# A change to a kernel

A Trainium2 kernel in Tile for eight cores. Each change is traced through the code before it is run; then its result is given, and at the end why.

## The inputs

From the reference program:

~~~python
kernel_name = 'mk_prb_d1_jaxref_r8_197b30'
_drawn_inputs = setup_float32
def setup_float32(seed: int=0):
    np.random.seed(seed)
    _w = jnp.asarray
    def _L0_attn_setup():
        import jax, jax.numpy as jnp
        import numpy as np
        import math
        HIDDEN = 128
        HEADS = 16
        HEAD_DIM = HIDDEN // HEADS
        key = jax.random.key(0)
        ks = jax.random.split(key, 7)
        B, S = (2, 256)
        scale = 1.0 / math.sqrt(HIDDEN)
        return {'x': jax.random.normal(ks[0], (B, S, HIDDEN), dtype=jnp.float32), 'Wq': jax.random.normal(ks[1], (HIDDEN, HIDDEN), dtype=jnp.float32) * scale, 'Wk': jax.random.normal(ks[2], (HIDDEN, HIDDEN), dtype=jnp.float32) * scale, 'Wv': jax.random.normal(ks[3], (HIDDEN, HIDDEN), dtype=jnp.float32) * scale, 'Wo': jax.random.normal(ks[4], (HIDDEN, HIDDEN), dtype=jnp.float32) * scale, 'quantum_phase': jax.random.normal(ks[5], (HEADS, HEAD_DIM), dtype=jnp.float32), 'quantum_amplitude': jnp.ones((HEADS, HEAD_DIM), dtype=jnp.float32)}
    _L0_attn_in = _L0_attn_setup()
    def _L0_ffn_setup():
        import jax, jax.numpy as jnp
        import numpy as np
        TOP_K = 2
        key = jax.random.key(0)
        k1, k2, k3, k4 = jax.random.split(key, 4)
        B, S, H, F, E = (2, 256, 128, 352, 8)
        hidden_states = jax.random.normal(k1, (B, S, H), dtype=jnp.float32)
        wqkv = jax.random.normal(k2, (3 * E, H), dtype=jnp.float32) * 0.02
        w1 = jax.random.normal(k3, (E, 2 * F, H), dtype=jnp.float32) * 0.02
        w2 = jax.random.normal(k4, (E, H, F), dtype=jnp.float32) * 0.02
        return {'hidden_states': hidden_states, 'wqkv': wqkv, 'w1': w1, 'w2': w2}
    _L0_ffn_in = _L0_ffn_setup()
    _d = {'L0_attn_x': _L0_attn_in['x'], 'L0_attn_Wq': _L0_attn_in['Wq'], 'L0_attn_Wk': _L0_attn_in['Wk'], 'L0_attn_Wv': _L0_attn_in['Wv'], 'L0_attn_Wo': _L0_attn_in['Wo'], 'L0_attn_quantum_phase': _L0_attn_in['quantum_phase'], 'L0_attn_quantum_amplitude': _L0_attn_in['quantum_amplitude'], 'L0_ffn_wqkv': _L0_ffn_in['wqkv'], 'L0_ffn_w1': _L0_ffn_in['w1'], 'L0_ffn_w2': _L0_ffn_in['w2']}
    _x0 = _d['L0_attn_x']
    _d['L0_attn_x'] = jax.random.normal(jax.random.fold_in(jax.random.key(0), 1), (1, 2048, 128), dtype=_x0.dtype)
    del _x0
    return _d
def setup_float32(seed=0):
    import zlib
    import numpy as np
    out = dict(_drawn_inputs(seed))
    spreads = {'L0_attn_quantum_amplitude': (1.0, 0.6)}
    factors = {'L0_attn_Wq': 3.564,
     'L0_attn_Wk': 3.18,
     'L0_attn_quantum_phase': 3.175,
     'L0_ffn_wqkv': 8.0,
     'L0_ffn_w1': 8.0,
     'L0_ffn_w2': 8.0}
    for name, (base, spread) in spreads.items():
        noise = np.random.default_rng([zlib.crc32(name.encode()), seed]).standard_normal(out[name].shape)
        drawn = base * np.exp(spread * noise) if base else spread * noise
        out[name] = jnp.asarray(drawn.astype(out[name].dtype))
    for name, factor in factors.items():
        out[name] = (out[name] * factor).astype(out[name].dtype)
    return out
def setup_inputs():
    return {k: jnp.asarray(v).astype(jnp.bfloat16) for k, v in setup_float32(0).items()}
~~~

## The kernel

This version passes the check below.

~~~python
import contextlib
import math
import numpy as np
import ml_dtypes
import concourse.bass as bass
import concourse.tile as tile
from concourse import mybir
F32 = mybir.dt.float32
F16 = mybir.dt.float16
BF = mybir.dt.bfloat16
I32 = mybir.dt.int32
OP = mybir.AluOpType
AF = mybir.ActivationFunctionType
AX = mybir.AxisListType
CORES = ("core_a", "core_b", "hbm")
ALL = [list(range(8))]
S = 2048
T = 16
OFF = 72.0
MS = 64.0
def input_shard_spec():
    return {
        "L0_attn_Wq": (None, CORES),
        "L0_attn_Wk": (None, CORES),
        "L0_attn_Wv": (None, CORES),
        "L0_attn_quantum_phase": (CORES, None),
        "L0_attn_quantum_amplitude": (CORES, None),
        "L0_ffn_w1": (CORES, None, None),
        "L0_ffn_w2": (CORES, None, None),
    }
NB, NP = 8, 8
def bc(ap, axis, n):
    a = ap.unsqueeze(axis)
    shape = list(a.shape)
    shape[axis] = n
    return a.to_broadcast(shape)
def kernel(tc: tile.TileContext, ins: dict, outs: list) -> None:
    nc = tc.nc
    x = ins["L0_attn_x"]
    out = outs[0]
    w1, w2, wqkv = ins["L0_ffn_w1"], ins["L0_ffn_w2"], ins["L0_ffn_wqkv"]
    Wo = ins["L0_attn_Wo"]
    tok = (np.arange(128)[:, None] * T + np.arange(T)[None, :]).astype(np.float64)
    ang = 2 * np.pi * tok / S
    sel_np = np.zeros((128, 36))
    for g in range(4):
        for d in range(9):
            sel_np[32 * g + d, 9 * (g % 2) + d] = 2.0 ** -14 if d < 8 else 1.0
            sel_np[32 * g + d, 18 + 9 * (g % 2) + d] = 1.0
    tri_np = np.broadcast_to(np.tril(np.ones((8, 8)), -1).reshape(1, 64), (128, 64))
    c32_np = np.concatenate([np.cos(ang), np.sin(ang), np.eye(128), tri_np], 1).astype(np.float32)
    sh = np.zeros((128, 128))
    sh[(np.arange(128) + 1) % 128, np.arange(128)] = 1.0
    c16_np = np.concatenate([
        np.eye(128).astype(ml_dtypes.bfloat16).view(np.uint16),
        (np.eye(128) - 1.0 / 128).astype(ml_dtypes.bfloat16).view(np.uint16),
        np.eye(128).astype(np.float16).view(np.uint16),
        sh.astype(np.float16).view(np.uint16),
        sel_np.astype(ml_dtypes.bfloat16).view(np.uint16)], 1).view(ml_dtypes.bfloat16)
    d32 = nc.inline_tensor(c32_np, name="c_f32")
    d16 = nc.inline_tensor(c16_np, name="c_b16")
    ET = mybir.EngineType
    with contextlib.ExitStack() as es:
        P = es.enter_context(tc.sbuf_pool(name="main", bufs=1))
        WK = es.enter_context(tc.sbuf_pool(name="work", bufs=2))
        PS = es.enter_context(tc.psum_pool(name="psS", bufs=2))
        PA = es.enter_context(tc.psum_pool(name="psA", bufs=1))
        PM = es.enter_context(tc.psum_pool(name="psM", bufs=1))
        PF = es.enter_context(tc.psum_pool(name="psF", bufs=2))
        es.enter_context(tc.manual_schedule(engines={ET.PE, ET.Activation, ET.DVE, ET.SP, ET.Pool}))
        def misc(shape, dt):
            return PM.tile(shape, dt, name="m", tag="m")
        def fbank(shape, dt):
            return PF.tile(shape, dt, name="f", tag="f")
        def warm(n, dst=None):
            if dst is None:
                dst = fbank([128, 512], F32)[:]
            while n > 0:
                w = min(n, 512)
                nc.tensor.matmul(dst[:, 0:w], lhsT=c16[:, 0:128], rhs=(xs[:, 0:4, :].rearrange("p t c -> p (t c)"))[:, 0:w], start=True, stop=True)
                n -= w
        acc = PA.tile([128, 2, 256], F32, name="acc")
        acc2 = acc[:].rearrange("p b c -> p (b c)")
        xs = P.tile([128, T, 128], BF, name="xs")
        xv = x.rearrange("o (p t) h -> (o p) t h", t=T)
        ph = P.tile([128, 16], BF, name="ph")
        am = P.tile([128, 16], BF, name="am")
        c16 = P.tile([128, 548], BF, name="c16")
        c32 = P.tile([128, 224], F32, name="c32")
        wn = P.tile([128, 3, 16], BF, name="wn")
        nc.scalar.dma_start(out=c16[:, 0:256], in_=d16[:, 0:256])
        nc.gpsimd.dma_start(out=ph[:], in_=ins["L0_attn_quantum_phase"].rearrange("h d -> (h d)").partition_broadcast(128))
        nc.scalar.dma_start(out=am[:], in_=ins["L0_attn_quantum_amplitude"].rearrange("h d -> (h d)").partition_broadcast(128))
        nc.scalar.preload_act_table(AF.Sin)
        for q in range(4):
            nc.sync.dma_start(out=xs[:, 4 * q:4 * q + 4, :], in_=xv[:, 4 * q:4 * q + 4, :])
        for i, n in enumerate(("q", "k", "v")):
            nc.gpsimd.dma_start(out=wn[:, i, :], in_=ins["L0_attn_W" + n][:, :])
        nc.sync.dma_start(out=c16[:, 256:548], in_=d16[:, 256:548])
        nc.sync.dma_start(out=c32[:], in_=d32[:])
        w1n = P.tile([88, 8, 128], BF, name="w1n")
        w2n = P.tile([128, 352], BF, name="w2n")
        nc.sync.dma_start(out=w1n[:], in_=w1[0, :, :].rearrange("(c p) h -> p c h", p=88))
        nc.sync.dma_start(out=w2n[:], in_=w2[0, :, :])
        wr = P.tile([24, 128], BF, name="wr")
        nc.sync.dma_start(out=wr[:], in_=wqkv[:, :])
        wo = P.tile([128, 128], BF, name="wo")
        nc.sync.dma_start(out=wo[:], in_=Wo[:, :])
        pid = nc.sync.partition_id()
        xo = P.tile([128, 2, 128], BF, name="xo")
        nc.sync.dma_start(out=xo[:], in_=xv[:, bass.ds(pid * 2, 2), :])
        idb, cmat, idh, shm = c16[:, 0:128], c16[:, 128:256], c16[:, 256:384].bitcast(F16), c16[:, 384:512].bitcast(F16)
        cs = c32[:, 0:32].rearrange("p (a t) -> p a t", a=2)
        sel, sel1 = c16[:, 512:530], c16[:, 530:548]
        idf, tri = c32[:, 32:160], c32[:, 160:224].rearrange("p (a b) -> p a b", a=8)
        KN = P.tile([128, T, 2, 32], F16, name="KN")
        QN = P.tile([128, T, 2, 2, 32], F16, name="QN")
        V = P.tile([128, T, 2, 32], F16, name="V")
        KS = P.tile([128, 2, 2, 32], F16, name="KS")
        WS = P.tile([128, 1088], BF, name="WS")
        U32 = mybir.dt.uint32
        flat = lambda t: t[:].rearrange("p t h d -> p (t h d)").bitcast(U32)
        nc.vector.memset(flat(KN), 0)
        nc.vector.memset(KN[:, :, :, 0:1], MS)
        nc.vector.memset(QN[:].rearrange("p t r h d -> p (t r h d)").bitcast(U32), 0)
        nc.vector.memset(KS[:].rearrange("p h g d -> p (h g d)").bitcast(U32), 0)
        avg = P.tile([128, 1], BF, name="avg")
        nc.gpsimd.memset(avg[:], 1.0 / 128)
        eps = P.tile([128, 1], F32, name="eps")
        nc.gpsimd.memset(eps[:], 1e-5)
        tix = P.tile([128, T, 2], I32, name="tix")
        nc.gpsimd.iota(tix[:], pattern=[[1, T], [0, 2]], base=0, channel_multiplier=0)
        nc.gpsimd.memset(flat(V), 0)
        nc.gpsimd.memset(V[:, :, :, 8:9], 2.0 ** -14)
        nc.gpsimd.memset(WS[96:128, 960:1088], 0.0)
        KB = P.tile([128, 2, T // 2, 128], F16, name="KB")
        nc.gpsimd.memset(KB[:].rearrange("p g j c -> p (g j c)").bitcast(U32), 0)
        KST = P.tile([128, 2, 128], F16, name="KST")
        nc.gpsimd.memset(KST[:].rearrange("p h c -> p (h c)").bitcast(U32), 0)
        mo = P.tile([128, 4, 16], F32, name="mo")
        RND = 1.5 * 2.0 ** 23
        nc.vector.tensor_scalar(mo[:, 0, :], ph[:], 1.0 / (2 * math.pi), 0.25, OP.mult, OP.add)
        nc.vector.tensor_scalar(mo[:, 1, :], mo[:, 0, :], RND, -RND, OP.add, OP.add)
        nc.vector.tensor_tensor(mo[:, 2, :], mo[:, 0, :], mo[:, 1, :], OP.subtract)
        nc.scalar.activation(mo[:, 3, :], mo[:, 2, :], AF.Sin, scale=6.283185)
        nc.scalar.preload_act_table(AF.Sqrt)
        xT = P.tile([128, T, 128], BF, name="xT")
        xc2 = P.tile([128, T, 128], BF, name="xc2")
        kz = KN[:].rearrange("p t h d -> p (t h d)")
        for _ in range(4):
            nc.tensor.matmul(acc2, lhsT=kz[:, 0:128], rhs=kz[:, 0:512], start=True, stop=True)
        def xq(q):
            pt = (misc if q == 2 else fbank)([128, 4, 128], BF)
            for t in range(4):
                nc.tensor.transpose(pt[:, t, :], xs[:, 4 * q + t, :], idb)
            nc.vector.tensor_copy(xT[:, 4 * q:4 * q + 4, :], pt[:])
        def center(q):
            c = acc2 if q == 2 else PS.tile([128, 512], F32, name="cq", tag="s")[:]
            nc.tensor.matmul(c, lhsT=cmat, rhs=xT[:, 4 * q:4 * q + 4, :].rearrange("p t c -> p (t c)"), start=True, stop=True)
            nc.scalar.activation(xc2[:, 4 * q:4 * q + 4, :].rearrange("p t c -> p (t c)"), c, AF.Square)
        mod2 = P.tile([128, 2, 16], F32, name="mod2")
        wc = P.tile([128, 48], F16, name="wc")
        pj = []
        def proj(u):
            pj.append(fbank([128, 8, 64], F32))
            for t in range(8):
                nc.tensor.matmul(pj[u][:, t, 0:48], lhsT=xT[:, 8 * u + t, :], rhs=wc[:], start=True, stop=True)
        xq(0)
        xq(1)
        xq(2)
        for i, c in enumerate((8.0 ** -0.25, 2.0 ** -0.5)):
            nc.vector.scalar_tensor_tensor(mod2[:, i, :], mo[:, 3, :], c, am[:], OP.mult, OP.mult)
        center(0)
        center(1)
        psw = misc([128, 3, 16], F32)
        nc.tensor.matmul(psw[:].rearrange("p a b -> p (a b)"), lhsT=cmat, rhs=wn[:].rearrange("p a b -> p (a b)"), start=True, stop=True)
        nc.vector.tensor_tensor(wc[:, 0:32].rearrange("p (a b) -> p a b", a=2), psw[:, 0:2, :], bc(mod2[:, 0, :], 1, 2), OP.mult)
        nc.vector.tensor_tensor(wc[:, 32:48], psw[:, 2, :], mod2[:, 1, :], OP.mult)
        xq(3)
        center(2)
        proj(0)
        center(3)
        proj(1)
        pvar = misc([128, T], F32)
        for t in range(T):
            nc.tensor.matmul(pvar[:, t:t + 1], lhsT=xc2[:, t, :], rhs=avg[:], start=True, stop=True)
        wt = PS.tile([128, 2, 1024], BF, name="wt", tag="s")
        for c in range(8):
            nc.tensor.transpose(wt[:, 0, 88 * c:88 * c + 88], w1n[:, c, :], idb[0:88, 0:88])
        for c in range(3):
            n = 96 if c == 2 else 128
            nc.tensor.transpose(wt[0:n, 1, 128 * c:128 * c + 128], w2n[:, 128 * c:128 * c + n], idb)
        warm(2560, acc2)
        n2 = P.tile([128, T, 2], F32, name="n2")
        nm = P.tile([128, 2], F32, name="nm")
        oh = P.tile([128, T, 2], F32, name="oh")
        sd = P.tile([128, T], F32, name="sd")
        rs = P.tile([128, T], F32, name="rs")
        ab = P.tile([128, 2, T], F32, name="ab")
        kv = P.tile([128, T, 32], F32, name="kv")
        ks = P.tile([128, T, 2, 8], F32, name="ks")
        kr = P.tile([128, 2, 8], F32, name="kr")
        oa = P.tile([128, 2, 2, T], F32, name="oa")
        ar = P.tile([128, 2, 2], F32, name="ar")
        for u in range(2):
            nc.vector.tensor_reduce(n2[:, 8 * u:8 * u + 8], pj[u][:, :, 16:32].rearrange("p t (h d) -> p t h d", h=2), AX.X, OP.max, apply_absolute_value=True)
        nc.vector.scalar_tensor_tensor(n2[:].bitcast(I32), n2[:].bitcast(I32), -16, tix[:], OP.bitwise_and, OP.bitwise_or)
        nc.vector.tensor_reduce(nm[:], n2[:].rearrange("p t h -> p h t"), AX.X, OP.max)
        for u in range(2):
            nc.scalar.copy(kv[:, 8 * u:8 * u + 8, :], pj[u][:, :, 16:48])
            if u == 0:
                nc.scalar.activation(sd[:], pvar[:], AF.Sqrt, bias=eps[:])
        nc.scalar.preload_act_table(AF.Exp)
        nc.vector.tensor_tensor(oh[:], n2[:], bc(nm[:], 1, T), OP.is_equal)
        nc.vector.reciprocal(rs[:], sd[:])
        for u in range(2):
            nc.vector.tensor_tensor(ks[:, 8 * u:8 * u + 8], pj[u][:, :, 16:32].rearrange("p t (h d) -> p t h d", h=2), bc(oh[:, 8 * u:8 * u + 8], 3, 8), OP.mult)
        nc.vector.tensor_tensor(ab[:], cs, bc(rs[:], 1, 2), OP.mult)
        def rot(dst, c0, t0, t1, cs=(0, 1)):
            for u in range(2):
                lo, hi = max(t0, 8 * u), min(t1, 8 * u + 8)
                for a in cs:
                    if lo < hi:
                        nc.vector.tensor_tensor(dst[:, lo:hi, :, 1 + 8 * a:9 + 8 * a],
                                                pj[u][:, lo - 8 * u:hi - 8 * u, c0:c0 + 16].rearrange("p t (h d) -> p t h d", h=2),
                                                bc(bc(ab[:, a, lo:hi], 2, 2), 3, 8), OP.mult)
        nc.vector.tensor_reduce(kr[:], ks[:].rearrange("p t h d -> p h d t"), AX.X, OP.add)
        nc.vector.tensor_tensor(oa[:], bc(ab[:], 1, 2), bc(oh[:].rearrange("p t h -> p h t"), 2, 2), OP.mult)
        rot(QN[:, :, 0], 0, 0, 4, (0,))
        nc.vector.tensor_reduce(ar[:], oa[:], AX.X, OP.add)
        rot(QN[:, :, 0], 0, 0, 4, (1,))
        KSd = KS[:].rearrange("p h g d -> p (h g d)")
        for h in range(2):
            nc.vector.tensor_tensor(KSd[:, 96 * h + 1:96 * h + 17].rearrange("p (a d) -> p a d", a=2), bc(kr[:, h], 1, 2), bc(ar[:, h], 2, 8), OP.mult)
        for a in range(2):
            nc.gpsimd.tensor_tensor(KN[:, :, :, 1 + 8 * a:9 + 8 * a], kv[:, :, 0:16].rearrange("p t (h d) -> p t h d", h=2), bc(bc(ab[:, a], 2, 2), 3, 8), OP.mult)
        vr = P.tile([128, T + 1, 16], F16, name="vr")
        nc.gpsimd.tensor_tensor(vr[:, 0:T, :], kv[:, :, 16:32], bc(rs[:], 2, 16), OP.mult)
        def qrep(t0, n):
            nc.vector.tensor_copy(QN[:, t0:t0 + n, 1], QN[:, t0:t0 + n, 0])
        def qxpose(dst, t0, n, eng):
            pt = misc([128, n, 128], F16)
            for t in range(n):
                src = QN[:, t0 + t] if isinstance(t0, int) else QN[:, bass.ds(t0 + t, 1)].rearrange("p o r h d -> p (o r) h d")
                nc.tensor.transpose(pt[:, t, :], src.rearrange("p r h d -> p (r h d)"), idh)
            eng(dst, pt[:])
        QT1, q2s = {}, {}
        def qt1(k):
            QT1[k] = WK.tile([128, 4, 128], F16, name="qt1", tag="qt1")
            qxpose(QT1[k][:], 4 * k, 4, nc.vector.tensor_copy)
        QT1[0] = WK.tile([128, 4, 128], F16, name="qt1", tag="qt1")
        qxpose(QT1[0][:, 0:2], 0, 2, nc.scalar.copy)
        WA = P.tile([128, 8, 1088], BF, name="WA")
        def share(dst, src, pat="R p f -> S p R f"):
            with tc.collective(replica_groups=ALL, shared_outs=[dst], sems=1) as cc:
                (recv,) = cc.sems
                inc = cc.remote_dma_broadcast_einops(dst, src, remote_sem=recv, repeat=pat)
                cc.wait_inc(recv, inc, acquire=[dst])
        kst = acc2[0:64, 0:128].bitcast(F16)
        for h in range(2):
            nc.tensor.transpose(kst[:, 128 * h:128 * h + 128], KS[:, h].rearrange("p g d -> p (g d)"), idh)
        nc.vector.tensor_copy(KST[0:64].rearrange("p h c -> p (h c)"), kst)
        qrep(0, 4)
        KT = P.tile([128, 8, 128], F16, name="KT")
        def ktmake():
            pt = PS.tile([128, 2, 8, 128], F16, name="ktp", tag="s")
            for j in range(8):
                nc.tensor.transpose(pt[:, j // 4, j % 4, :], KN[:, 2 * j:2 * j + 2, :, :].rearrange("p t h d -> p (t h d)"), idh)
            for j in range(2):
                nc.scalar.copy(KT[:, 4 * j:4 * j + 4, :], pt[:, j, 0:4, :])
        ktmake()
        def submax(b):
            ps = misc([128, 2, 2, 128], F32)
            for t in range(2):
                nc.tensor.matmul(ps[:, t].rearrange("p h c -> p (h c)"), lhsT=QT1[b // 2][:, 2 * (b % 2) + t, :], rhs=KST[:].rearrange("p h c -> p (h c)"), start=True, stop=True)
            sm = WK.tile([128, 2, 2], F32, name="sm", tag="sm")
            nc.vector.tensor_reduce(sm[:], ps[:], AX.X, OP.max)
            nc.vector.tensor_scalar(QN[:, 2 * b:2 * b + 2, :, :, 0], bc(sm[:], 2, 2), OFF, -1.0 / MS, OP.add, OP.mult)
        def q2make(b, n=2):
            q2 = WK.tile([128, 2 * n, 128], F16, name="qt2", tag=f"qt2{n}")
            qxpose(q2[:], 2 * b, 2 * n, nc.vector.tensor_copy)
            for j in range(n):
                q2s[b + j] = q2[:, 2 * j:2 * j + 2, :]
        nc.scalar.copy(WS[:, 0:704], wt[:, 0, 0:704])
        nc.scalar.copy(WS[:, 704:960], wt[:, 1, 0:256])
        nc.scalar.copy(WS[0:96, 960:1088], wt[0:96, 1, 256:384])
        submax(0)
        warm(2048, acc2)
        q2make(0, 1)
        warm(1024, acc2)
        psv = misc([128, 16], F32)
        nc.tensor.matmul(psv[:], lhsT=shm, rhs=vr[:, 0, :], start=True, stop=True)
        nc.vector.tensor_copy(vr[:, T, :], psv[:])
        for h in range(2):
            nc.gpsimd.tensor_tensor(V[:, :, h, 0:8], vr[:, 0:T, 8 * h:8 * h + 8], vr[:, 1:T + 1, 8 * h:8 * h + 8], OP.add)
        share(WA[:], WS[:])
        rot(QN[:, :, 0], 0, 4, 16)
        qrep(4, 12)
        for j, eng in ((4, nc.vector), (0, nc.gpsimd)):
            for g in range(2):
                eng.tensor_copy(KB[32 * g:32 * g + 32, g, j:j + 4, :], KT[32 * g:32 * g + 32, j:j + 4, :])
        wrT = P.tile([128, 24], F32, name="wrT")
        def wrmake():
            pt = misc([128, 24], BF)
            nc.tensor.transpose(pt[:], wr[:], idb[0:24, 0:24])
            nc.vector.tensor_copy(wrT[:], pt[:])
        xno = P.tile([128, 2, 128], F32, name="xno")
        xT32 = P.tile([128, 2, 128], F32, name="xT32")
        xTb = P.tile([128, 256], BF, name="xTb")
        mx = P.tile([128, 2, 24], F32, name="mx")
        pe = P.tile([128, 2, 8, 8], F32, name="pe")
        pm = P.tile([128, 2, 8], F32, name="pm")
        den = P.tile([128, 2, 8], F32, name="den")
        lg = P.tile([128, 2, 8], F32, name="lg")
        rk = P.tile([128, 2, 8, 8], F32, name="rk")
        rq = P.tile([128, 2, 8, 8], F32, name="rq")
        mk = P.tile([128, 2, 8], F32, name="mk")
        top = P.tile([128, 2], F32, name="top")
        cden = P.tile([128, 2], F32, name="cden")
        cw = P.tile([128, 2, 8], F32, name="cw")
        so = P.tile([128, 2, 6], F32, name="so")
        ma = P.tile([128, 2, 2], F32, name="ma")
        ro = P.tile([128, 2], F32, name="ro")
        mhalf = P.tile([128, 2], F32, name="mhalf")
        nc.gpsimd.memset(mhalf[:], -0.5)
        def own_st():
            for t in range(2):
                nc.vector.bn_stats(so[:, t, :], xo[:, t, :])
            for t in range(2):
                nc.vector.bn_aggr(ma[:, t, :], so[:, t, :])
            nc.gpsimd.tensor_scalar(ro[:], ma[:, :, 1], 1e-5, None, OP.add)
            nc.gpsimd.tensor_tensor(ro[:], ro[:], mhalf[:], OP.pow)
        def own_xn():
            for t in range(2):
                nc.vector.tensor_scalar(xno[:, t, :], xo[:, t, :], ma[:, t, 0:1], ro[:, t:t + 1], OP.subtract, OP.mult)
        def own_xT():
            pt = misc([128, 2, 128], F32)
            for t in range(2):
                nc.tensor.transpose(pt[:, t, :], xno[:, t, :], idf)
            nc.vector.tensor_copy(xT32[:], pt[:])
            nc.vector.tensor_copy(xTb[:], xT32[:].rearrange("p t c -> p (t c)"))
        def router1():
            pr = misc([128, 2, 24], F32)
            for t in range(2):
                nc.tensor.matmul(pr[:, t, :], lhsT=xT32[:, t, :], rhs=wrT[:], start=True, stop=True)
            nc.vector.tensor_copy(mx[:], pr[:])
            nc.gpsimd.tensor_tensor(pe[:], bc(mx[:, :, 0:8], 3, 8), bc(mx[:, :, 8:16], 2, 8), OP.mult)
        def router2():
            nc.vector.tensor_reduce(pm[:], pe[:], AX.X, OP.max)
            nc.gpsimd.tensor_tensor(pe[:], pe[:], bc(pm[:], 3, 8), OP.subtract)
        def router3():
            nc.scalar.activation(pe[:], pe[:], AF.Exp)
        def router4():
            nc.vector.tensor_reduce(den[:], pe[:], AX.X, OP.add)
            nc.vector.reciprocal(den[:], den[:])
            nc.gpsimd.tensor_tensor(pe[:], pe[:], bc(den[:], 3, 8), OP.mult)
            nc.gpsimd.tensor_tensor(pe[:], pe[:], bc(mx[:, :, 16:24], 2, 8), OP.mult)
        def router5():
            nc.vector.tensor_reduce(lg[:], pe[:], AX.X, OP.add)
            nc.vector.tensor_reduce(top[:], lg[:], AX.X, OP.max)
            nc.vector.tensor_tensor(rk[:], bc(lg[:], 2, 8), bc(lg[:], 3, 8), OP.is_equal)
            nc.gpsimd.tensor_tensor(rk[:], rk[:], bc(tri, 1, 2), OP.mult)
            nc.vector.tensor_tensor(rq[:], bc(lg[:], 2, 8), bc(lg[:], 3, 8), OP.is_gt)
            nc.gpsimd.tensor_tensor(rk[:], rk[:], rq[:], OP.add)
            nc.gpsimd.tensor_tensor(lg[:], lg[:], bc(top[:], 2, 8), OP.subtract)
        def router5b():
            nc.vector.tensor_reduce(mk[:], rk[:], AX.X, OP.add)
        def router6():
            nc.scalar.activation(lg[:], lg[:], AF.Exp)
        def router7():
            nc.vector.scalar_tensor_tensor(lg[:], mk[:], 2.0, lg[:], OP.is_lt, OP.mult)
            nc.vector.tensor_reduce(cden[:], lg[:], AX.X, OP.add)
            nc.vector.reciprocal(cden[:], cden[:])
            nc.vector.scalar_tensor_tensor(cw[:], lg[:], 0.5, bc(cden[:], 2, 8), OP.mult, OP.mult)
        evy = P.tile([128, 8, 2, 128], BF, name="evy")
        ysend = P.tile([128, 2, 128], BF, name="ysend")
        yacc = P.tile([128, 2, 128], F32, name="yacc")
        F = {}
        def h1(dst, e, off, n):
            nc.tensor.matmul(dst, lhsT=WA[:, e, off:off + n], rhs=xTb[:], start=True, stop=True)
        def f_pe1a(e):
            pa = fbank([128, 2, 256], F32)
            for c in range(2):
                h1(pa[:, c, :], e, 128 * c, 128)
            F[e] = dict(pa=pa)
        def f_pe1b(e):
            p2 = fbank([128, 2, 256], F32)
            h1(p2[0:96, 0, :], e, 256, 96)
            h1(p2[0:96, 1, :], e, 608, 96)
            F[e]["p2"] = p2
        def f_act1(e):
            f = F[e]
            f["th"] = WK.tile([128, 3, 256], F32, name="th", tag="th")
            nc.scalar.activation(f["th"][:, 0:2, :], f["pa"][:], AF.Tanh, scale=0.5)
        def f_act2(e):
            f = F[e]
            nc.scalar.activation(f["th"][0:96, 2, :], f["p2"][0:96, 0, :], AF.Tanh, scale=0.5)
        def f_dve1a(e):
            f = F[e]
            f["u"] = WK.tile([128, 3, 256], F32, name="u", tag="u")
            f["he"] = WK.tile([128, 3, 256], BF, name="he", tag="he")
            nc.vector.scalar_tensor_tensor(f["u"][:, 0:2, :], f["th"][:, 0:2, :], 1.0, f["pa"][:], OP.add, OP.mult)
        def f_dve1b(e):
            f = F[e]
            u, th, p2 = f["u"], f["th"], f["p2"]
            nc.vector.scalar_tensor_tensor(u[0:96, 2, :], th[0:96, 2, :], 1.0, p2[0:96, 0, :], OP.add, OP.mult)
            nc.vector.tensor_tensor(f["he"][0:96, 2, :], u[0:96, 2, :], p2[0:96, 1, :], OP.mult)
        def f_pe2(e):
            pg = fbank([128, 2, 256], F32)
            for c in range(2):
                h1(pg[:, c, :], e, 352 + 128 * c, 128)
            F[e]["pg"] = pg
        def f_dve2(e):
            f = F[e]
            nc.vector.tensor_tensor(f["he"][:, 0:2, :], f["u"][:, 0:2, :], f["pg"][:], OP.mult)
        def f_pe3(e):
            he = F[e]["he"]
            py = misc([128, 2, 128], F32)
            for t in range(2):
                for c in range(3):
                    n = 96 if c == 2 else 128
                    nc.tensor.matmul(py[:, t, :], lhsT=he[0:n, c, 128 * t:128 * t + 128], rhs=WA[0:n, e, 704 + 128 * c:832 + 128 * c], start=(c == 0), stop=(c == 2))
            F[e]["py"] = py
        def f_dve3(e):
            py = F[e]["py"]
            for t in range(2):
                dst = ysend if e == 7 else yacc
                src = xo if e == 0 else yacc
                nc.vector.scalar_tensor_tensor(dst[:, t, :], py[:, t, :], cw[:, t, e:e + 1], src[:, t, :], OP.mult, OP.add)
        def ffn_share():
            share(evy[:].rearrange("p r t c -> p r (t c)"), ysend[:].rearrange("p t c -> p (t c)"))
        NS = NB * NP
        P0 = 3
        pts, o = {}, {}
        fc = P.tile([128, T], BF, name="fc")
        ones = P.tile([128, 1], BF, name="ones")
        nc.gpsimd.memset(ones[:], 1.0)
        evs = [P.tile([128, 512], F16, name=f"ev{k}") for k in range(4)]
        def scores(i):
            b, k, par = i // NP, i % NP // 2, i % 2
            sc = PS.tile([128, 2, 2, 256], F32, name="sc", tag="s")
            for jj in range(2):
                for h in range(2):
                    g = 2 * par + h
                    a, r = (KT[32 * g:32 * g + 32], q2s[b][32 * g:32 * g + 32]) if par or i < 4 else (KB[:, g], q2s[b])
                    nc.tensor.matmul(sc[:, h, jj, :], lhsT=a[:, 2 * k + jj, :], rhs=r.rearrange("p t c -> p (t c)"), start=True, stop=True)
            return sc
        def expo(i, sc):
            pt = WK.tile([128, 2, 2, 256], BF, name="pt", tag="pt", bufs=6)
            nc.scalar.activation(pt[:], sc[:], AF.Exp)
            pts[i] = pt
        def pv2(i, last=NP // 2 - 1):
            b, k = i // NP, i % NP // 2
            for jj in range(2):
                for par in range(2):
                    for h in range(2):
                        g = 2 * par + h
                        nc.tensor.matmul(acc[32 * g:32 * g + 32, b % 2, :], lhsT=V[:, 2 * (2 * k + jj) + par, h, :], rhs=pts[i + par][:, h, jj, :], start=(k + jj == 0), stop=(k == last and jj == 1))
        def nat7():
            nat = misc([128, 2, 2, 9], F32)
            for t in range(2):
                nc.tensor.matmul(nat[:, t].rearrange("p h d -> p (h d)"), lhsT=o[7][0][:, 128 * t:128 * t + 128], rhs=sel1, start=(t == 0), stop=False)
            o[7].append(nat)
        def pvn(i):
            nat = o[7][1]
            k, par = i % NP // 2, i % 2
            for jj in range(2):
                for h in range(2):
                    for t in range(2):
                        nc.tensor.matmul(nat[:, t, h, :], lhsT=pts[i][:, h, jj, 128 * t:128 * t + 128], rhs=V[:, 2 * (2 * k + jj) + par, h, 0:9],
                                         start=False, stop=(jj + par + h + t == 4))
        def fin7():
            nat = o[7].pop()
            rl = P.tile([128, 2, 2], F32, name="rl7")
            on = P.tile([128, 2, 2, 8], F16, name="on7")
            nc.vector.reciprocal(rl[:], nat[:, :, :, 8])
            nc.vector.scalar_tensor_tensor(on[:], nat[:, :, :, 0:8], 2.0 ** -14, bc(rl[:], 3, 8), OP.mult, OP.mult)
            o[7].append(on)
        def fin1(b, n):
            oT = WK.tile([128, 256 * n], BF, name="oT", tag=f"oT{n}")
            nc.vector.tensor_copy(oT[:], acc[:, b % 2:b % 2 + n, :].rearrange("p b c -> p (b c)"))
            o[b] = [oT]
        def fin2(b, n):
            oT = o[b][0]
            nat = misc([128, 2 * n, 2, 9], F32)
            for t in range(2 * n):
                nc.tensor.matmul(nat[:, t].rearrange("p h d -> p (h d)"), lhsT=oT[:, 128 * t:128 * t + 128], rhs=sel, start=True, stop=True)
            rl = WK.tile([128, 2 * n, 2], F32, name="rl", tag=f"rl{n}")
            on = WK.tile([128, 2 * n, 2, 8], F16, name="on", tag=f"on{n}")
            nc.vector.reciprocal(rl[:], nat[:, :, :, 8])
            nc.vector.tensor_tensor(on[:], nat[:, :, :, 0:8], bc(rl[:], 3, 8), OP.mult)
            o[b].append(on)
        def fin3(b, n, dst=None):
            on = o[b][1]
            po = misc([16, 2 * n, 128], F16)
            for t in range(2 * n):
                nc.tensor.transpose(po[:, t, :], on[:, t].rearrange("p h d -> p (h d)"), idh)
            if dst is not None:
                nc.vector.tensor_copy(dst, po[:].rearrange("p t c -> p (t c)"))
                return
            osend = WK.tile([16, 256 * n], F16, name="osend", tag=f"osend{n}")
            nc.vector.tensor_copy(osend[:], po[:].rearrange("p t c -> p (t c)"))
            share(evs[b // 2][:, 256 * (b % 2):256 * (b % 2 + n)], osend[:], "R p f -> S (R p) f")
        def fin4(b, n, check=True):
            ev = evs[b // 2][:, 256 * (b % 2):256 * (b % 2 + n)]
            pf = fbank([128, 2 * n, 128], F32)
            for t in range(2 * n):
                nc.tensor.matmul(pf[:, t, :], lhsT=ev[:, 128 * t:128 * t + 128], rhs=wo[:], start=True, stop=True)
            ot = WK.tile([128, 2 * n, 128], BF, name="ot", tag=f"ot{n}", bufs=4 if n == 2 else 2)
            nc.vector.tensor_tensor(ot[:], pf[:], evy[:, b:b + n].rearrange("p r t c -> p (r t) c"), OP.add)
            if check:
                nc.vector.tensor_scalar(fc[:, 2 * b:2 * b + 2 * n], pf[:, :, 0], 0.0, 0.0, OP.mult, OP.is_equal)
            nc.sync.dma_start(out=out.rearrange("o (p t) h -> (o p) t h", t=T)[:, 2 * b:2 * b + 2 * n, :], in_=ot[:])
        def exact():
            nc.vector.memset(QN[:, :, :, :, 0:1], 0.0)
            mp = P.tile([128, 2, 2, 2], F32, name="mp")
            oall = P.tile([16, S], F16, name="oall")
            with tc.For_i(0, NB, 1) as b:
                qe = WK.tile([128, 2, 128], F16, name="qe", tag="qe")
                qxpose(qe[:], 2 * b, 2, nc.vector.tensor_copy)
                for t in range(2):
                    for g in range(4):
                        se = PS.tile([128, 2, 512], F32, name="se", tag="s")
                        for c in range(2):
                            nc.tensor.matmul(se[:, c, :], lhsT=qe[32 * g:32 * g + 32, t, :], rhs=KT[32 * g:32 * g + 32, 4 * c:4 * c + 4, :].rearrange("p j c -> p (j c)"), start=True, stop=True)
                        nc.vector.tensor_reduce(mp[:, t, g % 2, g // 2:g // 2 + 1], se[:].rearrange("p a c -> p (a c)"), AX.X, OP.max)
                sm = WK.tile([128, 2, 2], F32, name="sm", tag="sm")
                nc.vector.tensor_reduce(sm[:], mp[:], AX.X, OP.max)
                nc.vector.tensor_scalar(QN[:, bass.ds(2 * b, 2), :, :, 0], bc(sm[:], 2, 2), -1.0 / MS, None, OP.mult)
                q2 = WK.tile([128, 2, 128], F16, name="qx", tag="qx")
                qxpose(q2[:], 2 * b, 2, nc.vector.tensor_copy)
                q2s[0] = q2[:]
                for i in range(NP):
                    expo(i, scores(i))
                    if i % 2:
                        pv2(i - 1)
                fin1(0, 1)
                fin2(0, 1)
                fin3(0, 1, oall[:, bass.ds(256 * b, 256)])
            for k in range(4):
                share(evs[k][:], oall[:, 512 * k:512 * k + 512], "R p f -> S (R p) f")
            for k in range(4):
                fin4(2 * k, 2, False)
        A = {i: [] for i in range(NS)}
        M = {p: [] for p in range(NS // 2)}
        D = {p: [] for p in range(NS // 2)}
        E = {p: [] for p in range(NS // 2)}
        def at(d, i, f, *a):
            d[i].append((f, a))
        FIN = [(0, 2), (2, 2), (4, 2), (6, 1), (7, 1)]
        for b, n in FIN[:4]:
            at(M, 4 * (b + n), fin1, b, n)
        at(M, 0, qxpose, QT1[0][:, 2:4], 2, 2, nc.vector.tensor_copy)
        at(M, 0, submax, 1)
        at(D, 0, own_st)
        at(E, 0, wrmake)
        at(D, 1, own_xn)
        at(M, 2, q2make, 1, 1)
        at(E, 2, own_xT)
        at(M, 3, router1)
        at(D, 3, router2)
        at(A, 8, router3)
        at(D, 4, router4)
        at(D, 5, router5)
        at(D, 6, router5b)
        at(A, 14, router6)
        at(D, 7, router7)
        at(M, 4, qt1, 1)
        at(M, 5, submax, 2)
        at(E, 5, submax, 3)
        at(E, 6, q2make, 2)
        for k in range(2, 4):
            at(M, 8 * k - (7 if k == 2 else 8), qt1, k)
            at(M, 8 * k - 4, submax, 2 * k)
            at(M, 8 * k - 3, submax, 2 * k + 1)
            at(M, 8 * k - 2, q2make, 2 * k)
        for b, n in FIN[:3]:
            at(M, 4 * (b + n) + (2 if b == 0 else 1), fin2, b, n)
            at(M, 4 * (b + n) + (3 if b == 0 else 2), fin3, b, n)
        for e in range(8):
            p = P0 + 3 * e
            at(E, p, f_pe1a, e)
            at(A, 2 * p + 2, f_act1, e)
            at(D, p + 1, f_dve1a, e)
            at(E, p + 1, f_pe1b, e)
            at(A, 2 * p + 4, f_act2, e)
            at(D, p + 2, f_dve1b, e)
            at(E, p + 2, f_pe2, e)
            at(D, p + 3, f_dve2, e)
        for e in range(8):
            p = P0 + 3 * e + (5 if e == 0 else 4 if e < 7 else 3)
            at(E, p, f_pe3, e)
            at(E, p, f_dve3, e)
        at(D, P0 + 25, ffn_share)
        at(E, 28, fin2, 6, 1)
        at(E, 29, fin4, 0, 2)
        at(E, 29, fin3, 6, 1)
        at(E, 30, fin4, 2, 2)
        def run(d, i):
            for f, a in d[i]:
                f(*a)
        for i in range(NS):
            sc = scores(i)
            if i % 2 == 0 and i:
                p = i // 2 - 1
                if p < 2 or p >= P0 + 24:
                    warm(768 if p < 2 else 256)
                run(E, p)
            expo(i, sc)
            run(A, i)
            if i % 2:
                p = i // 2
                if i >= 3:
                    pv2(i - 3, NP // 2 - (2 if i == NS - 1 else 1))
                if i == NS - 1:
                    fin1(7, 1)
                    nat7()
                    pvn(i - 1)
                elif p < 2:
                    warm(768)
                run(M, p)
                run(D, p)
        pvn(NS - 1)
        fin7()
        fin3(7, 1)
        for b, n in FIN[2:]:
            fin4(b, n)
        fi = P.tile([1, 1], I32, name="fi")
        pc = misc([1, T], F32)
        nc.tensor.matmul(pc[:], lhsT=ones[:], rhs=fc[:], start=True, stop=True)
        with nc.allow_low_precision("a count"):
            nc.vector.tensor_reduce(fi[:], pc[:], AX.X, OP.add)
        good = nc.values_load(fi[0:1, 0:1], min_val=0, max_val=S)
        with tc.If(good < S, preferred_fallthrough_block=False):
            exact()
~~~

## The check

Each version is built for the chip and then run in the instruction-level simulator with its race detector on. The run must end, and the outputs must be finite and agree with the reference within bounds. A version can fail by a data race, a semaphore race, a deadlock, NaN or inf, wrong values, a read of memory that it has not written, or a refusal by the build. The simulator fills memory that was never written with NaN and refuses most reads of bytes that still belong to an earlier tile. Tile gives a tile its slot at its first write; tiles of one tag take their slots in the order in which the code first writes them, while other ready work may be reordered; a deadlock over slots is found when the kernel is built. The race detector takes semaphore waits and drains, with what follows from them, as order. Queue order serves between TensorE's matmuls and transposes, except in the row-tile case below; on another engine it does not order a compute instruction's write after an earlier compute instruction's read, whatever the distance. It also counts as data races, when nothing orders them, two engines on one PSUM bank and 32-partition quadrant, reads included; two matmuls from different row tiles of one tiling mode into one bank and quadrant; and two Pool instructions in which different Q7 cores both read or both write the same 16 partitions, the cores being counted from each operand's start partition. A wait on an engine's compute instruction covers its earlier compute instructions. Most reads of SBUF or PSUM bytes last written under another tensor's name are refused, padding included.

## Change 1, to the kernel above

~~~diff
--- before.py
+++ after.py
@@ -294,11 +294,10 @@
         for h in range(2):
             nc.gpsimd.tensor_tensor(V[:, :, h, 0:8], vr[:, 0:T, 8 * h:8 * h + 8], vr[:, 1:T + 1, 8 * h:8 * h + 8], OP.add)
         share(WA[:], WS[:])
-        rot(QN[:, :, 0], 0, 4, 16)
-        qrep(4, 12)
-        for j, eng in ((4, nc.vector), (0, nc.gpsimd)):
+        def kbmake(eng, j):
             for g in range(2):
                 eng.tensor_copy(KB[32 * g:32 * g + 32, g, j:j + 4, :], KT[32 * g:32 * g + 32, j:j + 4, :])
+        kbmake(nc.gpsimd, 0)
         wrT = P.tile([128, 24], F32, name="wrT")
         def wrmake():
             pt = misc([128, 24], BF)
@@ -551,22 +550,25 @@
         for b, n in FIN[:4]:
             at(M, 4 * (b + n), fin1, b, n)
         at(M, 0, qxpose, QT1[0][:, 2:4], 2, 2, nc.vector.tensor_copy)
-        at(M, 0, submax, 1)
+        at(M, 0, kbmake, nc.vector, 4)
+        at(M, 0, rot, QN[:, :, 0], 0, 4, 16)
+        at(M, 0, qrep, 4, 12)
+        at(E, 0, submax, 1)
         at(D, 0, own_st)
-        at(E, 0, wrmake)
+        at(E, 1, wrmake)
         at(D, 1, own_xn)
         at(M, 2, q2make, 1, 1)
         at(E, 2, own_xT)
-        at(M, 3, router1)
-        at(D, 3, router2)
-        at(A, 8, router3)
-        at(D, 4, router4)
-        at(D, 5, router5)
-        at(D, 6, router5b)
-        at(A, 14, router6)
-        at(D, 7, router7)
+        at(E, 3, router1)
+        at(D, 4, router2)
+        at(A, 10, router3)
+        at(D, 5, router4)
+        at(D, 6, router5)
+        at(D, 7, router5b)
+        at(A, 16, router6)
+        at(D, 8, router7)
         at(M, 4, qt1, 1)
-        at(M, 5, submax, 2)
+        at(E, 4, submax, 2)
         at(E, 5, submax, 3)
         at(E, 6, q2make, 2)
         for k in range(2, 4):
@@ -604,7 +606,7 @@
             if i % 2 == 0 and i:
                 p = i // 2 - 1
                 if p < 2 or p >= P0 + 24:
-                    warm(768 if p < 2 else 256)
+                    warm(768 if p < 2 else 256, None if p else acc2)
                 run(E, p)
             expo(i, sc)
             run(A, i)
@@ -617,7 +619,7 @@
                     nat7()
                     pvn(i - 1)
                 elif p < 2:
-                    warm(768)
+                    warm(768, None if p else acc2)
                 run(M, p)
                 run(D, p)
         pvn(NS - 1)
~~~

### Trace

1. The diff, hunk by hunk.
- Hunk 1: `rot(..., 4, 16)` and `qrep(4, 12)` leave the preamble. The KB copies become `kbmake(eng, j)`, of which only the Pool half, j=0, is still issued there.
- Hunk 2: M[0] gains `kbmake(nc.vector, 4)`, `rot` and `qrep`. `submax(1)` goes from M[0] to E[0], `wrmake` from E[0] to E[1], `router1` from M[3] to E[3], router2 to router7 one pair later, and `submax(2)` from M[5] to E[4]. Buffers: QN, KB, KT, pj (tag "f"), tag "m", `mx`, `pe`, `lg`, `cw`.
- Hunks 3 and 4: `warm` with p=0 writes `acc2` in place of a fresh "f" tile.

2. Trip times. `run(M, p)` and `run(D, p)` happen at i=2p+1, `run(E, p)` at i=2p+2 after `scores(i)`, and A[i] after `expo(i)`. So M[0] is at i=1, E[0] at 2, D[1] at 3, E[1] at 4, M[2] at 5, E[2] at 6, E[3] at 8, D[4] at 9, E[4] at 10.

3. Does `scores` read KB before the vector half is issued? The path is `if par or i < 4 else (KB[:, g], q2s[b])`. KB is first read at i=4, with k=2 and `2 * k + jj` = 4, 5; i=6 reads 6, 7. Both come from `kbmake(nc.vector, 4)`, issued at i=1. i=8 reads j=0, 1 from the Pool half, issued before the loop. The zeros elsewhere come from the KB memset, issued far earlier. KT, the source, is written by `ktmake` on ScalarE in the preamble. In `kbmake` input and output start at the same partition, and the copy has one input, SBUF to SBUF. Writers precede readers in program order on the same tile, so Tile places the waits.

4. Does anything read QN 4..15 before `rot` and `qrep` at i=1? The M[0] `qxpose` reads t=2, 3 and `q2make(1, 1)` reads t=2, 3; both were filled by the preamble `rot(..., 0, 4)` and `qrep(0, 4)`. The first reader of t>=4 is `qt1(1)` at M[4], i=9. `qrep(4, 12)` copies column 0 as well, which is still the memset zero; `submax(2)` writes column 0 of t=4, 5 at i=10, later. So no maximum is overwritten. `submax(1)` writes t=2, 3, outside the 4..15 range.

5. Are the pj banks still alive at i=1? `rot` reads `pj[u]`, two tiles of tag "f" with 2 slots. A third "f" tile would need pj[0] released. Before the change, `warm(768)` at i=1 took one; issued ahead of `rot` on PE it would have needed a release that comes only after the `rot` behind it. Now p=0 gives `acc2` at i=1 and at i=2. The next fbank is `warm(768, None)` at i=3, p=1, after `rot` in program order, and it waits on DVE reads that depend on nothing behind it. The preamble warms (2560, 2048, 1024) all name acc2. `f_pe1a(0)` comes at i=8. No cycle forms on "f", and no TensorE write enters a pj bank while DVE reads it.

6. Does the warm write into `acc2` damage a sum? acc is one bank, 2 x 256 fp32. The earlier DVE read of it is the `kst` copy, a tracked read before the later warms. The p=0 warms are issued at i=1 and i=2; the first `pv2(0)` is at i=3, with `start=(k + jj == 0)` true for k=0, jj=0 in each of the four quadrants. Per the Trainium skill's PSUM page, the first matmul clears the written bits of the bank in the quadrants it writes and overwrites, so the warm data vanish. Both are TensorE with K=128 on full rows, so no row tile differs, and writes land in issue order. No engine reads acc until `fin1(0, 2)` at M[8].

7. Tag "m" has one slot. The order is now: qxpose (i=1), submax(1) (2), wrmake (4), q2make(1,1) (5), own_xT (6), router1 (8), qt1(1) (9), submax(2) (10), submax(3) (12), q2make(2) (14), then `f_pe3(0)` with its `f_dve3` at 18. Each tile's DVE reader is issued directly behind its PE writers, so the next tile waits on something ahead of it. Does DVE stall ahead of one? At i=1 DVE holds the qxpose copy, kbmake, rot, qrep and own_st: inputs the qxpose tile `pt`, KT, pj, ab, QN, xo, none coming from later PE work. This closes.

8. Are `submax` inputs ready? submax(1) reads QT1[0] columns 2, 3, copied at i=1. `q2make(1, 1)` at i=5 follows submax(1) at i=2, and scores(8) uses q2s[1]. submax(2) at i=10 reads QT1[1] from i=9; submax(3) is at 12, q2make(2) at 14, scores(16) after that. `qt1(2)` at M[9] recycles the QT1[0] slot, whose last reader was submax(1).

9. Router chain: wrT at i=4, xno at 3, xT32 at 6, router1 at 8 (first in E[3], since it is registered before `f_pe1a`), router2 at 9, router3 at A[10], router4 at 11, router5 at 13, router5b at 15, router6 at A[16], router7 at 17. `f_dve3(0)`, which reads `cw`, is in E[P0 + 5] = E[8], i=18. One trip remains, so cw is written first. router3 on ScalarE precedes `f_act2(0)` in A[10]; it waits on Pool's subtraction, which waits on DVE at i=9. router6 waits on router5 at i=13; DVE up to there needs only f_act2(0) from A[10]. No circular wait.

10. `exact()` uses scores with i from 0 to 7 and KB whole, QN whole; all written by i=1. The arguments of `at(M, 0, rot, QN[:, :, 0], 0, 4, 16)` match `rot(dst, c0, t0, t1)`. No new tile is created, so space is unchanged.

11. Weighing: the riskiest new access is the late `rot` read of pj while "f" slots are wanted; `None if p else acc2` keeps both p=0 warms off that tag. The second, warm into acc2, is closed by the start flags at i=3. No fault was found, so the forecast is a clean run.

Verdict before the run: it passes the check (chance of passing: 88 in 100).

### Result

The version passed the check.

## Why change 1 passed

A near version deadlocked:

~~~text
concourse.bass_interp.DeadlockException: Deadlock detected!
Tile f_408 (needed by I-409, InstMatmult from kernel.py::80) is waiting for a slot of tag 'f' (without tag= or offset=, a tile's tag is its name) of pool 'psF' (bufs=2); all of that tag's slots are held by f_220, f_232.
If the tiles on a line above must be live at the same time, raise bufs= for their tag or give some of them another tag.
Core 0, ins I-410, InstMatmult from kernel.py::80 deadlocked waiting for instruction I-409, InstMatmult from kernel.py::80 to start in instruction I-410
[cut]
~~~

From that version to this one:

~~~diff
--- before.py
+++ after.py
@@ -607,5 +607,5 @@
                 p = i // 2 - 1
                 if p < 2 or p >= P0 + 24:
-                    warm(768 if p < 2 else 256)
+                    warm(768 if p < 2 else 256, None if p else acc2)
                 run(E, p)
             expo(i, sc)
@@ -620,5 +620,5 @@
                     pvn(i - 1)
                 elif p < 2:
-                    warm(768)
+                    warm(768, None if p else acc2)
                 run(M, p)
                 run(D, p)
~~~

The change moves the remaining `rot(QN[:, :, 0], 0, 4, 16)` from before the loop to M[0], so the two `pj` tiles, both of tag "f" with `bufs=2`, stay live until `rot` has read them at i=1. Any tile of tag "f" first written before that has no slot. One call stood there: `warm(768)` at i=1, issued just before `run(M, p)`. The `warm` at i=2 comes after `rot` in program order, so it would only have waited for `rot`.

The near version kept both on a fresh "f" tile. Its message says `f_408` waits for a slot while `f_220` and `f_232` hold all of them. Line 80 of the printed kernel is the matmul in `warm`, and the last two "f" tiles before the `warm(768)` at i=1 are `pj[0]` and `pj[1]`, so these two hold the slots and `f_408` is the tile of that warm. PE work behind that warm, the M[0] `qxpose` transposes, feeds a DVE copy that stands ahead of `rot` on DVE, so the slots could never be released: a cycle, found by the tools through slot order.

`None if p else acc2` sends both p=0 warms into `acc2`, which needs no new slot. Those sums are then discarded: the first `pv2(0)` at i=3 has `start=(k + jj == 0)` true in each quadrant, and the Trainium skill's PSUM page says such a matmul clears the written bits and overwrites. The next "f" tile comes at i=3, after `rot`.

On a chip. No chip run of this version is shown, and a pass in the simulator leaves that open.

The trace in hindsight. The forecast was right, and step 5 decided it: it named the wait on `rot` that the near version then showed, and the line that removes it, though not the `qxpose` copy that closes the cycle. Step 6 closes the risk which that line brings in. Two details are false and change nothing. In step 9 DVE up to i=13 needs not only `f_act2(0)` but also `router3` from A[10], which `router4` reads, and `f_act1(0)` from A[8]; all of them are ahead of `router6` on ScalarE. In step 10 `exact()` does not use KB whole: with i from 0 to 7 `scores` reads KB only at i=4 and i=6, which is j=4 to 7. The pass settles, for this checker, the doubts on `acc2`, on the late `kbmake` and on the router chain. No step rested on left-out lines.

To carry over. When the last read of a pooled tile is moved later in a manually scheduled kernel, list every tile of that tag first written before the new place, and check that the reader does not stand behind work queued after such a write.
